# A change to a kernel

A Trainium2 kernel in raw Bass. Each change is traced through the code before it is run; then its result is given, and at the end why.

## The inputs

From the reference program:

~~~python
kernel_name = 'mk_early_fusion_d1_tok_img1024_r4_38bcdd'
~~~

The reference program's inputs, by name, type and shape:

~~~text
x: float32 [64, 3, 84, 84]
txt: float32 [64, 77, 256]
L0_tok_W: float32 [768, 256]
L0_attn_Wq: float32 [256, 256]
L0_attn_Wk: float32 [256, 256]
L0_attn_Wv: float32 [256, 256]
L0_attn_gq: float32 [16]
L0_attn_gk: float32 [16]
L0_attn_Wo: float32 [256, 256]
L0_attn_bo: float32 [256]
L0_attn_ln_w: float32 [256]
L0_attn_ln_b: float32 [256]
L0_ffn_Wg: float32 [256, 8]
L0_ffn_W1: float32 [8, 256, 1024]
L0_ffn_b1: float32 [8, 1024]
L0_ffn_W2: float32 [8, 1024, 256]
L0_ffn_b2: float32 [8, 256]
~~~

## The kernel

This version passes the check below. Parts that the changes do not touch are left out, as marked.

~~~python
from contextlib import ExitStack
import numpy as np
import concourse.bass as bass
from concourse import mybir
F32 = mybir.dt.float32
BF16 = mybir.dt.bfloat16
I32 = mybir.dt.int32
U32 = mybir.dt.uint32
ALU = mybir.AluOpType
ACT = mybir.ActivationFunctionType
AX = mybir.AxisListType
P = 128
B, C_IN, IMG, PATCH = 64, 3, 84, 16
GRID = IMG // PATCH
N_PATCH = GRID * GRID
N_TXT = 77
N = N_PATCH + N_TXT
D = 256
KC = D // P
FLAT = C_IN * PATCH * PATCH
FLATC = FLAT // P
TOKENS = B * N
HEADS, HD = 16, 16
THRESH, SHARP = 0.29514, 15.0
LN_EPS, NORM_EPS = 1e-05, 1e-12
E, F = 8, 1024
FC = F // P
CAP = 2 * 2 * TOKENS // E
PAIR = 2
# ... lines 30 to 35 stand in the diff
GATE_AT, OUT_AT, BIASES = 2 * D, 2 * D + 2 * HEADS, 2 * D + 2 * HEADS + D
WCH = 1024
WCHUNKS = 2 * E * KC
TILE, PARTS = 256, 2
FULL, HALVES = 50, 9
TILES = FULL + HALVES
assert 2 * FULL + HALVES == 2 * TOKENS // P + E - 1 and HALVES >= E
CENTRE = TOKENS
ROWS = 2 * TOKENS
# ... lines 45 to 49 left out
    def __init__(self, eng, sem, per_round=0):
        self.eng, self.sem, self.n, self.base, self.per_round = eng, sem, 0, 0, per_round
    def mark(self, ins):
        self.n += 1
        return ins.then_inc(self.sem, 1)
    def settle(self):
        self.eng.wait_ge(self.sem, self.base + self.n)
    def do(self, ins):
        self.mark(ins)
        self.settle()
# ... lines 60 to 64 left out
    at = steps.n if steps else 0
# ... lines 66 to 72 left out
        steps.base, steps.n = 0, at + steps.per_round * rounds
    for s in range(loop_from + unroll * rounds, total):
        slot(s, s % unroll, known(s))
def wait_before_dma(eng, past, *waits):
    values = [v if isinstance(v, int) else eng.to_reg(v) for _, v in waits]
    eng.wait_ge(*past)
    for (sem, _), value in zip(waits, values):
        eng.wait_ge(sem, value)
def in_turn(steps, *chains):
    left = [(chain, 0) for chain in chains]
    while left:
        going = []
        for chain, last in left:
# ... lines 86 to 89 left out
        left = going
# ... lines 91 to 94 left out
        yield steps.mark(nc.vector.scalar_tensor_tensor(out=t, in0=t, scalar=-0.5, in1=x, op0=ALU.mult, op1=ALU.mult))
        last = nc.vector.scalar_tensor_tensor(out=y, in0=t, scalar=1.5, in1=y, op0=ALU.add, op1=ALU.mult)
        yield steps.mark(last) if n < NEWTON_ROUNDS - 1 else last.then_inc(done, 1)
def prepare_and_tokenise(nc, m, dram):
    DEPTH, LOADS = 4, -(-B * N_PATCH // P)
    width = lambda c: min(P, B * N_PATCH - P * c)
    with ExitStack() as ctx:
        sb = lambda n, s, d: ctx.enter_context(nc.sbuf_tensor(n, s, d))
        sem = lambda n: ctx.enter_context(nc.semaphore(n))
# ... lines 104 to 117 left out
        bias = sb("bias", [P, E * D // P], F32)
# ... lines 119 to 125 left out
        ps_tok = [ctx.enter_context(nc.psum_tensor(f"ps_tok{i}", [P, 512], F32)) for i in range(2)]
        ps_bias = ctx.enter_context(nc.psum_tensor("ps_bias", [P, 512], F32))
# ... lines 128 to 224 left out
        def _(dve):
# ... lines 226 to 281 left out
            for c in range(1, LOADS):
# ... lines 283 to 294 left out
                    copy_constants()
                if c == 10:
# ... lines 297 to 372 stand in the diff
        pb = lambda n: ctx.enter_context(nc.psum_tensor(n, [P, 512], F32))
        h = sb("h", [P, 2, PAIR, D], F32)
# ... lines 375 to 378 left out
        inv = sb("inv", [P, 2, NCOLS], F32)
        inv_t = sb("inv_t", [P, NCOLS], F32)
# ... lines 381 to 386 stand in the diff
        odd_qT = sb("odd_qT", [P, PAIR, KC, N], F32)
        ln_scale = sb("ln_scale", [P, PAIR], F32)
        ln_undo = sb("ln_undo", [P, RING, PAIR], F32)
        x2_shift = sb("x2_shift", [P, PAIR], F32)
# ... lines 391 to 397 left out
        h2 = sb("h2", [P, 2, PAIR, D], F32)
        x2T = sb("x2T", [P, PAIR, KC, N], F32)
        w_stage = sb("w_stage", [P, 2, WCH], F32)
        logits = sb("logits", [P, GB, E], F32)
        mask1 = sb("mask1", [P, GB, E], F32)
        mask2 = sb("mask2", [P, GB, E], F32)
        ex = sb("ex", [P, GB, E], F32)
        sg = sb("sg", [P, 2, GB, E], F32)
        top = sb("top", [P, GB, 8], F32)
# ... lines 407 to 413 stand in the diff
        bT, bQK0, bQK1, bV, bKT, bC = [pb(n) for n in ("bT", "bQK0", "bQK1", "bV", "bKT", "bC")]
        bS = ctx.enter_context(nc.psum_tensor("bS", [P, 2, 512], F32))
        bQK = [bQK0, bQK1]
        xT_ps = bT[:, 0:PAIR * KC * N].rearrange("p (b k n) -> p b k n", b=PAIR, k=KC)
# ... lines 418 to 430 stand in the diff
        block = ctx.enter_context(nc.Block())
        late = lambda x, n: x >= n
        def known(s):
            return lambda lag, count: 0 <= s - lag < count
# ... lines 435 to 440 stand in the diff
        def txt_of(s):
            v = dram["txt"].rearrange("(g b) n d -> g n b d", b=PAIR)
            return v[bass.ds(s, 1)].rearrange("o n b d -> (o n) b d")
        def rows_of(t, s):
            v = t[0:TOKENS, :].rearrange("(g b n) d -> g n b d", b=PAIR, n=N)
            return v[bass.ds(s, 1)].rearrange("o n b d -> (o n) b d")
        @block.sync
        def _(sp):
# ... lines 449 to 453 left out
            def slot(s, k, ok):
                o = s - OUT
                if ok(0, SLOTS):
                    if late(s, 2):
                        sp.wait_ge(q["w_hi_ready"], s - 1)
                        sp.wait_ge(q["w_lo_ready"], s - 1)
                    sp.dma_start(w_stage[:, s % 2], dram["w_ffn"][bass.ds(s, 1)].rearrange("o p c -> p (o c)")).then_inc(w_loaded[s % 2], 16)
                if ok(OUT, SLOTS):
                    sp.wait_ge(q["h2_ready"], o + 1)
                    sp.dma_start(rows_of(dram["out"], o), h2[0:N, o % 2]).then_inc(out_stored[o % 2], 16)
                if ok(OUT - 1, SLOTS):
# ... lines 465 to 471 stand in the diff
            run(sp, slot)
# ... lines 473 to 478 stand in the diff
                for b in range(PAIR):
                    for kc in range(KC):
                        mm = nc.tensor.transpose(xT_ps[:, b, kc, :], src[0:N, b, kc * P:(kc + 1) * P], m.ident_f[0:N, 0:N])
                mm.then_inc(done, 1)
            def product(out, at, b, hi, lo, cols, first=True):
                parts = [(x, w, kc) for kc in range(KC) for x, w in ((0, hi), (1, hi), (0, lo))]
                for i, (x, w, kc) in enumerate(parts):
                    mm = nc.tensor.matmul(out, x1T[:, at, b, x, kc, :], w[:, kc, cols], start=first and i == 0, stop=i == len(parts) - 1,
                                          skip_group_check=not first)
                return mm
            def exact(out, lhsT, b, w, cols, first=True):
# ... lines 490 to 504 stand in the diff
                def turn(b):
                    n = 2 * a + b
                    pe.wait_ge(q["qn_ready"], n + 1)
                    if late(n, 1):
                        pe.wait_ge(q["qkT_ready"], n)
                    for c in range(2 * KC):
                        mm = nc.tensor.transpose(qkT_ps[:, c, :], qn[0:N, b, c * P:(c + 1) * P], m.ident_f[0:N, 0:N])
                    mm.then_inc(q["qkT_done"], 1)
# ... lines 513 to 526 left out
                def collapse(pair, b):
# ... lines 528 to 538 left out
                    for c in range(KC):
                        for odd in range(2):
                            for j in range(4):
                                mm = nc.tensor.matmul(bC[32 * j:32 * j + 32, c * N:(c + 1) * N], v_pad[0:N, b, 4 * c + j, odd:odd + 2, :].rearrange("n x d -> n (x d)"),
                                                      sig[0:N, b, j // 2, j % 2, 2 * c + odd, :], start=odd == 0, stop=odd == 1, skip_group_check=True)
                    mm.then_inc(q["col_done"], 1)
                def project_qk(b):
                    if b == 0:
                        pe.wait_ge(q["x1T_hi"], p + 1)
# ... lines 548 to 555 stand in the diff
                    n = 2 * p + b
                    if late(n, 1):
# ... lines 558 to 561 left out
                    nc.tensor.matmul(bV[0:N, D:D + 2 * HEADS], m.ones[:, 0:N], m.bias_rows[:, GATE_AT:OUT_AT], start=False, stop=True,
                                     skip_group_check=True).then_inc(q["v_done"], 1)
# ... lines 564 to 567 left out
                if ok(1, SLOTS):
                    pe.wait_ge(q["x1_ready"], s)
                    if ok(ROUTE + 1, SLOTS):
                        pe.wait_ge(q["lg_read"], r)
# ... lines 572 to 581 stand in the diff
                        pe.wait_ge(q["h2_ready"], o)
                    nc.tensor.matmul(bV[0:N, :], m.ones[:, 0:N], m.bias_rows[:, OUT_AT:BIASES].unsqueeze(1).to_broadcast([P, PAIR, D]), start=True, stop=False,
                                     skip_group_check=True)
                    pe.wait_ge(q["c_ready"], 2 * o + 2)
                    for b in range(PAIR):
                        mm = exact(bV[0:N, b * D:(b + 1) * D], cT, b, m.w_out, slice(0, D), first=False)
                    mm.then_inc(q["wo_done"], 1)
# ... lines 589 to 596 left out
                if has_r:
                    pe.wait_ge(q["x2_ready"], r + 1)
# ... lines 599 to 605 stand in the diff
                    scores(a, 1, 1)
                if has_r:
                    pe.wait_ge(q["x2T_ready"], r + 1)
                    for b in range(PAIR):
                        mm = exact(lg_ps[0:N, b * E:(b + 1) * E], x2T, b, m.w_gate, slice(0, E))
                    mm.then_inc(q["lg_done"], 1)
# ... lines 612 to 617 left out
        def _(act):
            def slot(s, k, ok):
# ... lines 620 to 648 left out
                def squares_of(b):
# ... lines 650 to 653 left out
                    nc.scalar.activation(qk_sq[0:N, b], bQK[b][0:N, :], ACT.Square).then_inc(q["sq_ready"], 1)
                def keep_x2(b):
# ... lines 656 to 665 stand in the diff
                if has_o:
                    keep_gates(o, 1)
# ... lines 668 to 671 left out
                if ok(1, SLOTS):
                    act.wait_ge(q["x1T_done"], s)
# ... lines 674 to 692 left out
                if ok(ROUTE, SLOTS):
                    r = s - ROUTE
                    act.wait_ge(q["x2T_done"], r + 1)
# ... lines 696 to 698 left out
                if has_p:
                    keep_v(0)
                if has_a:
# ... lines 702 to 711 stand in the diff
        def _(pool):
# ... lines 713 to 736 stand in the diff
            v = nc.vector
            dve.wait_ge(q["pad_zero"], 1)
# ... lines 739 to 793 stand in the diff
                now, was = inv[0:N, k % 2], inv[0:N, (k + 1) % 2]
                def normalise(b):
                    if late(p, 1):
                        dve.wait_ge(q["qkT_done"], 2 * p + b - 1)
                    v.tensor_tensor(qn[0:N, b].rearrange("n (h d) -> n h d", d=HD), bQK[b][0:N, :].rearrange("n (h d) -> n h d", d=HD),
                                    now[:, NQK + b * 2 * HEADS:NQK + (b + 1) * 2 * HEADS].unsqueeze(2).to_broadcast([N, 2 * HEADS, HD]),
                                    ALU.mult).then_inc(q["qn_ready"], 1)
# ... lines 801 to 823 left out
                if has_a:
                    st.settle()
                    v.tensor_copy(gate_q[0:N], gate[0:N, :, 0:HEADS].unsqueeze(3).to_broadcast([N, PAIR, HEADS, HD])).then_inc(q["gate_q_ready"], 1)
                    v.tensor_tensor(gate[0:N, :, HEADS:], gate[0:N, :, HEADS:], ln_undo[0:N, a % RING].unsqueeze(2).to_broadcast([N, PAIR, HEADS]),
                                    ALU.mult).then_inc(q["gate_ready"], 1)
# ... lines 829 to 831 left out
                    for b in range(PAIR):
                        ins = v.tensor_tensor(
                            v_pad[0:N, b, :, 0:3:2, :], vg[0:N, b, 0:D].rearrange("n (j u d) -> n j u d", u=2, d=HD),
                            gate[0:N, b, HEADS:].rearrange("n (j u) -> n j u", u=2).unsqueeze(3).to_broadcast([N, HALF, 2, HD]), ALU.mult)
                    ins.then_inc(q["vgate_ready"], 1)
                if ok(1, SLOTS):
# ... lines 838 to 845 stand in the diff
                if has_o:
                    dve.wait_ge(q["wo_done"], o + 1)
                    dve.wait_ge(q["h_again_loaded"], 32 * (o + 1))
# ... lines 849 to 875 left out
                if has_p:
                    sum_squares(1)
                    st.settle()
                    st.mark(v.tensor_scalar(squares[0:N, NQK:NV2], squares[0:N, NQK:NV2], NORM_EPS * NORM_EPS, None, ALU.max))
# ... lines 880 to 890 stand in the diff
                in_turn(st, *chains)
                if ok(0, SLOTS) or has_p or has_o:
                    dve.wait_ge(q["inv_ready"], s + 1)
                if has_o:
                    if late(o, 1):
                        dve.wait_ge(q["x2_ready"], o)
                    v.scalar_tensor_tensor(out=x2_shift[0:N], in0=mv[0:N, 1, :, 0], scalar=-1.0, in1=now[:, NV2:NV1],
                                           op0=ALU.mult, op1=ALU.mult).then_inc(q["x2_shift_ready"], 1)
                if ok(0, SLOTS):
                    st.mark(v.tensor_tensor(ln_undo[0:N, s % RING], now[:, NR2:NCOLS], squares[0:N, NR2:NCOLS], ALU.mult))
                    st.mark(v.tensor_tensor(ln_scale[0:N], now[:, NV1:NR2], now[:, NR2:NCOLS], ALU.mult))
# ... lines 902 to 909 stand in the diff
                if ok(0, SLOTS):
                    st.settle()
                    if late(s, 1):
                        dve.wait_ge(q["x1T_done"], s)
                    for b in range(PAIR):
                        ins = v.tensor_scalar(x1[0:N, b], h[0:N, s % 2, b], mv[0:N, 0, b, 0:1], ln_scale[0:N, b:b + 1], ALU.subtract, ALU.mult)
                    ins.then_inc(q["x1_ready"], 1)
# ... lines 917 to 926 stand in the diff
    LOOP_FROM, UNROLL = 4, 2
    with ExitStack() as ctx:
        sb = lambda n, s, d: ctx.enter_context(nc.sbuf_tensor(n, s, d))
# ... lines 930 to 936 stand in the diff
        to_id = sb("to_id", [P, 2, PARTS], U32)
        weight = sb("weight", [P, 2, PARTS], F32)
        x = sb("x", [P, 2, PARTS, D], F32)
# ... lines 940 to 943 left out
        y = sb("y", [P, 2, PARTS, D], F32)
        bX = pb("bX")
        bH = [pb(f"bH{i}") for i in range(FC // 2)]
# ... lines 947 to 955 stand in the diff
        def run(eng, steps, slot):
            slots(eng, steps, slot, LOOP_FROM, UNROLL, (FULL - LOOP_FROM) // UNROLL, TOTAL)
# ... lines 958 to 961 left out
        def info(eng, which, t, top):
            return eng.value_load(m.tile_info[0:1, which, bass.ds(t, 1)], min_val=0, max_val=top)
        def uses(s, k, each):
            return (s - k % 2) * (each // 2) + each
        def gathers(s, k):
            if isinstance(s, int):
                return 16 * sum(row_parts(t) for t in range(s % 2, s + 1, 2))
            return uses(s, k, 16 * PARTS)
        @block.sync
        def _(sp):
# ... lines 972 to 983 stand in the diff
        def _(pool):
            nc.gpsimd.memset(b2_rows[:], 0.0).then_inc(q["b2_zero"], 1)
            def add(d, k, h):
                before = [(q["added"], 16 * (parts_before(d) + h))] if h or late(d, 1) else []
                wait_before_dma(pool, (q["b2_in"], 16), *([] if h else [(q["y_ready"], d + 1)]), *before)
                nc.gpsimd.indirect_dma_start(dram["out"], bass.IndirectOffsetOnAxis(ap=to_id[:, k % 2, h:h + 1], axis=0),
                                             y[:, k % 2, h], None, compute_op=ALU.add).then_inc(q["added"], 16)
# ... lines 991 to 1070 left out
            st = Steps(dve, q["dve_steps4"], FFN_STEPS)
# ... lines 1072 to 1121 left out
    wide = lambda x: np.broadcast_to(np.asarray(x).reshape(1, -1), (P, np.size(x)))
# ... lines 1123 to 1134 left out
        "tile_no": wide(np.arange(TILES)),
# ... lines 1136 to 1138 left out
class Kept:
    def __init__(self, nc, ctx):
        sb = lambda n, s, d: ctx.enter_context(nc.sbuf_tensor(n, s, d))
# ... lines 1142 to 1148 left out
        self.b1 = sb("b1", [P, E * FC], F32)
        self.tri = sb("tri", [P, P], BF16)
# ... lines 1151 to 1156 stand in the diff
        at = {}
        col = 0
        for name, width in CONSTS.items():
            at[name] = self.consts[:, col:col + width]
            col += width
        self.ident_f, self.tri_f, self.rev_e, self.index_e = at["ident_f"], at["tri_f"], at["rev_e"], at["index_e"]
        self.sign, self.centre, self.centre_e = at["sign"], at["centre"], at["centre_e"]
        self.first_tokens, self.pos_p, self.away = at["first_tokens"], at["pos_p"], at["away"]
        self.below, self.tile_no, self.odd = at["below"], at["tile_no"], at["odd"]
def build(nc, dram):
    dram = dict(dram)
    dram["tok"] = nc.dram_tensor("tok_rows", [B * N_PATCH, D], F32, kind="Internal").ap()
    dram["bias_parts"] = nc.dram_tensor("bias_part_rows", [3, E * D], BF16, kind="Internal").ap()
    dram["xln"] = nc.dram_tensor("xln_rows", [TOKENS, D], F32, kind="Internal").ap()
    dram["table"] = nc.dram_tensor("table_rows", [E * ROWS, 2], F32, kind="Internal").ap()
# ... lines 1172 to 1183 left out
    rows = lambda w: w.reshape(KC, P, -1).transpose(1, 0, 2)
    w1 = a["L0_ffn_W1"].reshape(E * KC, P, F)
    w2 = a["L0_ffn_W2"].reshape(E * 2, 4, P, D).transpose(0, 2, 1, 3).reshape(E * 2, P, 4 * D)
# ... lines 1187 to 1206 left out
    dram = {k[3:]: nc.dram_tensor(k, v.shape, mybir.dt.from_np(v.dtype), kind="ExternalInput").ap() for k, v in arrays.items()}
# ... lines 1208 to 1211 left out
~~~

## The check

Each version is built for the chip and then run in the instruction-level simulator with its race detector on. The run must end, and the outputs must be finite and agree with the reference within bounds. A version can fail by a data race, a semaphore race, a deadlock, NaN or inf, wrong values, a read of memory that it has not written, or a refusal by the build. The simulator fills memory that was never written with NaN and refuses most reads of bytes that still belong to an earlier tile. The race detector takes semaphore waits and drains, with what follows from them, as order. Queue order serves between TensorE's matmuls and transposes, except in the row-tile case below; on another engine it does not order a compute instruction's write after an earlier compute instruction's read, whatever the distance. It also counts as data races, when nothing orders them, two engines on one PSUM bank and 32-partition quadrant, reads included; two matmuls from different row tiles of one tiling mode into one bank and quadrant; and two Pool instructions in which different Q7 cores both read or both write the same 16 partitions, the cores being counted from each operand's start partition. A wait on an engine's compute instruction covers its earlier compute instructions. Most reads of SBUF or PSUM bytes last written under another tensor's name are refused, padding included.

## Change 1, to the kernel above

~~~diff
--- before.py
+++ after.py
@@ -30,6 +30,8 @@
 SLOTS = B // PAIR
 GROUP = 4
 GB = GROUP * PAIR
+SIZES = [GROUP] * 6 + [2, 2, 2, 1, 1]
+assert sum(SIZES) == SLOTS
 BIAS_PARTS = 3
 HALF = HEADS // 2
 QKV = 2 * D + D + 2 * HEADS
@@ -297,76 +299,99 @@
                     project_biases()
             split_bias_rows()
             st.settle()
-def plan_tiles(nc, m, st, small, large):
+def plan_tiles(nc, m, st, small, large, planned):
     v = nc.vector
     taken = [0]
     def room(width):
         taken[0] += width
         return small[:, taken[0] - width:taken[0]]
-    first, second, count, halves, full, begin, end, v_start, v_left, rest = [room(E) for _ in range(10)]
-    whole_i = room(E).bitcast(I32)
-    before = room(E * E).rearrange("p (a b) -> p a b", a=E)
+    first, second, count, halves, full, shift_in, rest = [room(E) for _ in range(7)]
+    whole_i, pairs_i = [room(E).bitcast(I32) for _ in range(2)]
+    before = [room(E * E).rearrange("p (a b) -> p a b", a=E) for _ in range(2)]
+    begin, end, v_start, v_left = [[room(E) for _ in range(2)] for _ in range(4)]
     any_, expert, start, left, rows = [room(TILES) for _ in range(5)]
-    own, other = [large[:, i * TILES * E:(i + 1) * TILES * E].rearrange("p (t e) -> p t e", e=E) for i in range(2)]
+    work = [[large[i][:, 0:FULL * E] for i in range(4)], [room(HALVES * E) for _ in range(4)]]
     n1, n2 = m.placed[:, 0:E], m.placed[:, E:2 * E]
-    def share(x, shift):
-        st.do(v.tensor_scalar(whole_i, x, float((1 << shift) - 1), None, ALU.add) if shift == HALF_BITS else v.tensor_copy(whole_i, x))
-        st.do(v.tensor_scalar(whole_i, whole_i, shift, None, ALU.arith_shift_right))
-    def queue(counts):
-        st.do(v.tensor_tensor(before, m.below.rearrange("p (a b) -> p a b", a=E), counts.unsqueeze(1).to_broadcast([P, E, E]), ALU.mult))
-        st.do(v.tensor_reduce(begin, before, AX.X, ALU.add))
-        st.do(v.tensor_tensor(end, begin, counts, ALU.add))
-    def assign(tiles, size):
+    def queue(i, counts):
+        yield st.mark(v.tensor_tensor(before[i], m.below.rearrange("p (a b) -> p a b", a=E), counts.unsqueeze(1).to_broadcast([P, E, E]), ALU.mult))
+        yield st.mark(v.tensor_reduce(begin[i], before[i], AX.X, ALU.add))
+        yield st.mark(v.tensor_tensor(end[i], begin[i], counts, ALU.add))
+    def assign(i, tiles, size, from_start, from_left):
         n = tiles.stop - tiles.start
         t_of = m.tile_no[:, 0:n].unsqueeze(2).to_broadcast([P, n, E])
         over = lambda ap: ap.unsqueeze(1).to_broadcast([P, n, E])
-        mine, work = own[:, tiles], other[:, tiles]
-        st.do(v.tensor_tensor(mine, t_of, over(begin), ALU.is_ge))
-        st.do(v.tensor_tensor(work, t_of, over(end), ALU.is_ge))
-        st.do(v.tensor_tensor(mine, mine, work, ALU.subtract))
-        st.do(v.scalar_tensor_tensor(out=v_start, in0=begin, scalar=float(-size), in1=v_start, op0=ALU.mult, op1=ALU.add))
-        st.do(v.scalar_tensor_tensor(out=v_left, in0=begin, scalar=float(size), in1=v_left, op0=ALU.mult, op1=ALU.add))
-        st.do(v.tensor_reduce(any_[:, tiles], mine, AX.X, ALU.add))
-        for value, out in ((m.index_e, expert), (v_start, start), (v_left, left)):
-            st.do(v.tensor_tensor(work, mine, over(value), ALU.mult))
-            st.do(v.tensor_reduce(out[:, tiles], work, AX.X, ALU.add))
-        st.do(v.tensor_tensor(rows[:, tiles], m.tile_no[:, 0:n], any_[:, tiles], ALU.mult))
-        st.do(v.tensor_scalar(rows[:, tiles], rows[:, tiles], float(size), None, ALU.mult))
-    HALF_BITS = P.bit_length() - 1
-    st.do(v.tensor_scalar(first, n1, float(CAP), None, ALU.min))
-    st.do(v.tensor_scalar(second, n1, -1.0, float(CAP), ALU.mult, ALU.add))
-    st.do(v.tensor_tensor(second, second, n2, ALU.min))
-    st.do(v.tensor_scalar(second, second, 0.0, None, ALU.max))
-    st.do(v.tensor_tensor(count, first, second, ALU.add))
-    share(count, HALF_BITS)
-    st.do(v.tensor_copy(halves, whole_i))
-    share(halves, 1)
-    st.do(v.tensor_copy(full, whole_i))
-    queue(full)
-    st.do(v.tensor_scalar(begin, begin, float(FULL), None, ALU.min))
-    st.do(v.tensor_scalar(end, end, float(FULL), None, ALU.min))
-    st.do(v.tensor_tensor(full, end, begin, ALU.subtract))
-    st.do(v.tensor_tensor(v_start, m.centre_e, first, ALU.subtract))
-    st.do(v.tensor_copy(v_left, count))
-    assign(slice(0, FULL), TILE)
-    st.do(v.scalar_tensor_tensor(out=halves, in0=full, scalar=-2.0, in1=halves, op0=ALU.mult, op1=ALU.add))
-    queue(halves)
-    st.do(v.tensor_scalar(rest, full, float(TILE), None, ALU.mult))
-    st.do(v.tensor_tensor(v_start, m.centre_e, first, ALU.subtract))
-    st.do(v.tensor_tensor(v_start, v_start, rest, ALU.add))
-    st.do(v.tensor_tensor(v_left, count, rest, ALU.subtract))
-    assign(slice(FULL, TILES), P)
-    st.do(v.tensor_tensor(start, start, rows, ALU.add))
-    st.do(v.tensor_tensor(left, left, rows, ALU.subtract))
-    for h in range(PARTS):
-        st.do(v.tensor_tensor(m.valid[:, :, h], left, m.pos_p[:, h:h + 1].to_broadcast([P, TILES]), ALU.is_gt))
-    st.do(v.tensor_copy(m.tile_info[:, 0, :], expert))
-    st.do(v.tensor_copy(m.tile_info[:, 1, :], start))
+        mine, w1, w2, w3 = [w.rearrange("p (t e) -> p t e", e=E) for w in work[i]]
+        st.mark(v.scalar_tensor_tensor(out=v_start[i], in0=begin[i], scalar=float(-size), in1=from_start, op0=ALU.mult, op1=ALU.add))
+        st.mark(v.scalar_tensor_tensor(out=v_left[i], in0=begin[i], scalar=float(size), in1=from_left, op0=ALU.mult, op1=ALU.add))
+        st.mark(v.tensor_tensor(mine, t_of, over(begin[i]), ALU.is_ge))
+        yield st.mark(v.tensor_tensor(w1, t_of, over(end[i]), ALU.is_ge))
+        yield st.mark(v.tensor_tensor(mine, mine, w1, ALU.subtract))
+        st.mark(v.tensor_reduce(any_[:, tiles], mine, AX.X, ALU.add))
+        st.mark(v.tensor_tensor(w2, mine, over(v_start[i]), ALU.mult))
+        st.mark(v.tensor_tensor(w3, mine, over(v_left[i]), ALU.mult))
+        yield st.mark(v.tensor_tensor(w1, mine, over(m.index_e), ALU.mult))
+        st.mark(v.scalar_tensor_tensor(out=rows[:, tiles], in0=m.tile_no[:, 0:n], scalar=float(size), in1=any_[:, tiles], op0=ALU.mult, op1=ALU.mult))
+        st.mark(v.tensor_reduce(start[:, tiles], w2, AX.X, ALU.add))
+        st.mark(v.tensor_reduce(left[:, tiles], w3, AX.X, ALU.add))
+        yield st.mark(v.tensor_reduce(expert[:, tiles], w1, AX.X, ALU.add))
+        st.mark(v.tensor_tensor(start[:, tiles], start[:, tiles], rows[:, tiles], ALU.add))
+        yield st.mark(v.tensor_tensor(left[:, tiles], left[:, tiles], rows[:, tiles], ALU.subtract))
+        st.mark(v.tensor_copy(m.tile_info[:, 0, tiles], expert[:, tiles]))
+        v.tensor_copy(m.tile_info[:, 1, tiles], start[:, tiles]).then_inc(planned, 1)
+        for h in range(PARTS):
+            ins = st.mark(v.tensor_tensor(m.valid[:, tiles, h], left[:, tiles], m.pos_p[:, h:h + 1].to_broadcast([P, n]), ALU.is_gt))
+        yield ins
+    def full_tiles():
+        yield from assign(0, slice(0, FULL), TILE, shift_in, count)
+    def half_tiles():
+        yield st.mark(v.tensor_tensor(full, end[0], begin[0], ALU.subtract))
+        st.mark(v.tensor_scalar(rest, full, float(TILE), None, ALU.mult))
+        yield st.mark(v.scalar_tensor_tensor(out=halves, in0=full, scalar=-2.0, in1=halves, op0=ALU.mult, op1=ALU.add))
+        st.mark(v.tensor_tensor(first, shift_in, rest, ALU.add))
+        st.mark(v.tensor_tensor(second, count, rest, ALU.subtract))
+        yield from queue(1, halves)
+        yield from assign(1, slice(FULL, TILES), P, first, second)
+    half_bits = P.bit_length() - 1
+    yield True
+    st.mark(v.tensor_scalar(first, n1, float(CAP), None, ALU.min))
+    yield st.mark(v.tensor_scalar(second, n1, -1.0, float(CAP), ALU.mult, ALU.add))
+    st.mark(v.tensor_tensor(shift_in, m.centre_e, first, ALU.subtract))
+    yield st.mark(v.scalar_tensor_tensor(out=second, in0=second, scalar=0.0, in1=n2, op0=ALU.max, op1=ALU.min))
+    yield st.mark(v.tensor_tensor(count, first, second, ALU.add))
+    yield st.mark(v.tensor_scalar(whole_i, count, float(P - 1), None, ALU.add))
+    yield st.mark(v.tensor_scalar(whole_i, whole_i, half_bits, None, ALU.arith_shift_right))
+    st.mark(v.tensor_copy(halves, whole_i))
+    yield st.mark(v.tensor_scalar(pairs_i, whole_i, 1, None, ALU.arith_shift_right))
+    yield st.mark(v.tensor_copy(full, pairs_i))
+    yield from queue(0, full)
+    st.mark(v.tensor_scalar(begin[0], begin[0], float(FULL), None, ALU.min))
+    yield st.mark(v.tensor_scalar(end[0], end[0], float(FULL), None, ALU.min))
+    left_over = [(full_tiles(), steps_now(st)), (half_tiles(), steps_now(st))]
+    while left_over:
+        going = []
+        for chain, last in left_over:
+            st.eng.wait_ge(st.sem, st.base + last)
+            if next(chain, None) is not None:
+                going.append((chain, st.n))
+        left_over = going
+        yield True
+def steps_now(st):
+    return st.n
 def fusion_attention(nc, m, dram):
-    PROJ, ATT, OUT, ROUTE, PLACE = 2, 3, 4, 5, 10
-    TOTAL = SLOTS + PLACE
+    PROJ, ATT, OUT, ROUTE = 2, 3, 4, 5
     RING = GROUP
-    CHOOSE_AT, PLACE_AT = (PLACE - 1) % RING, PLACE % RING
+    groups = [(sum(SIZES[:i]), n) for i, n in enumerate(SIZES)]
+    choose_in = {first + n + ROUTE: (first, n) for first, n in groups}
+    place_in = {first + n + ROUTE + 1: (first, n) for first, n in groups}
+    TOTAL = max(place_in) + 1
+    LAST = SLOTS - 1
+    scatter_in = {s: [] for s in range(TOTAL)}
+    for placed_in, (first, n) in place_in.items():
+        per_slot = 1 if n == GROUP and first + n < SLOTS - 2 * GROUP else 2
+        for c in range(first, first + n):
+            scatter_in[placed_in + (c - first) // per_slot].append((c, first + n))
+    group_of = [i for i, n in enumerate(SIZES) for _ in range(n)]
+    cols_of = lambda first, n: slice(PAIR * (first % GROUP), PAIR * (first % GROUP + n))
     with ExitStack() as ctx:
         sb = lambda n, s, d: ctx.enter_context(nc.sbuf_tensor(n, s, d))
         sem = lambda n: ctx.enter_context(nc.semaphore(n))
@@ -381,6 +406,7 @@
         x1 = sb("x1", [P, PAIR, D], F32)
         x2 = sb("x2", [P, PAIR, D], F32)
         qk_sq = sb("qk_sq", [P, PAIR, 2 * D], F32)
+        qk4 = qk_sq.rearrange("p g (b c) -> p g b c", b=PAIR)
         x1T = sb("x1T", [P, 2, PAIR, 2, KC, N], BF16)
         qn = sb("qn", [P, PAIR, 2 * D], F32)
         qkT = sb("qkT", [P, PAIR, 2 * KC, N], F32)
@@ -407,7 +433,7 @@
         masks = sb("masks", [P, GB, 2, E], BF16)
         places = sb("places", [P, GB, 2, E], F32)
         entry = sb("entry", [P, GB, 2, 2], F32)
-        slot_f = sb("slot_f", [P, GB, 2], F32)
+        slot_f = top[:, :, 4:6]
         slot_i = sb("slot_i", [P, GB, 2], U32)
         sums = sb("sums", [P, 2 * E], F32)
         sig_bias = sb("sig_bias", [P, 1], F32)
@@ -418,13 +444,14 @@
         qkT_ps = bKT[:, 0:2 * KC * N].rearrange("p (c n) -> p c n", c=2 * KC)
         lg_ps = bT[:, 4 * N:4 * N + PAIR * E]
         W = 2 * E
-        rank_ps, count_ps = bQK1[:, 0:GB * W], bQK1[:, GB * W:(GB + 1) * W]
+        rank_ps, count_ps = lambda n: bQK1[:, 0:PAIR * n * W], lambda n: bQK1[:, GB * W:(GB + 1) * W]
         names = """x1_ready x1T_done x1T_hi x1T_lo qk_done v_done v_copied sq_ready inv_ready
             qn_ready qkT_done qkT_ready score_done sig_ready gate_ready gate_q_ready x2_shift_ready vgate_ready
             col_done cg_ready c_ready wo_done h2_ready x2_ready xln_stored x2T_done x2T_ready lg_done
-            lg_read masks_ready pos_done pos_read entry_ready scattered w_hi_ready w_lo_ready dve_steps2
-            pad_zero bias_set ex_ready sg_ready h_again_loaded""".split()
+            lg_read masks_ready pos_done pos_read entry_ready w_hi_ready w_lo_ready dve_steps2
+            pad_zero bias_set ex_ready sg_ready h_again_loaded planned""".split()
         q = {n: sem(n) for n in names}
+        scattered = [sem(f"scattered{i}") for i in range(len(SIZES))]
         h_loaded = [sem(f"h_loaded{i}") for i in range(2)]
         w_loaded = [sem(f"w_loaded{i}") for i in range(2)]
         out_stored = [sem(f"out_stored{i}") for i in range(2)]
@@ -435,6 +462,8 @@
         def run(eng, slot):
             for s in range(TOTAL):
                 slot(s, s % RING, known(s))
+        def rows_of_x2(g):
+            return x1 if g == LAST else x2
         def tok_of(s):
             v = dram["tok"].rearrange("(g b n) d -> g n b d", b=PAIR, n=N_PATCH)
             return v[bass.ds(s, 1)].rearrange("o n b d -> (o n) b d")
@@ -465,7 +494,7 @@
                     load(h_again, o + 1, q["h_again_loaded"])
                 if ok(OUT + 1, SLOTS):
                     sp.wait_ge(q["x2_ready"], o)
-                    sp.dma_start(rows_of(dram["xln"], o - 1), x2[0:N]).then_inc(q["xln_stored"], 16)
+                    sp.dma_start(rows_of(dram["xln"], o - 1), rows_of_x2(o - 1)[0:N]).then_inc(q["xln_stored"], 16)
                 if ok(-2, SLOTS):
                     sp.wait_ge(q["x1_ready"], s + 1)
                     load(h[:, s % 2], s + 2, h_loaded[s % 2])
@@ -473,6 +502,12 @@
             for i in range(2):
                 sp.wait_ge(out_stored[i], 16 * SLOTS // 2)
             sp.wait_ge(q["xln_stored"], 16 * SLOTS)
+            sp.wait_ge(q["planned"], 2)
+            starts = [first_row(sp, m, t, P * PARTS) for t in range(2)]
+            for i, n in enumerate(SIZES):
+                sp.wait_ge(scattered[i], 64 * n)
+            for t, start in enumerate(starts):
+                load_tab(sp, m, dram, start, t, PARTS)
         @block.tensor
         def _(pe):
             def transposes(src, done):
@@ -490,15 +525,16 @@
                 for kc in range(KC):
                     mm = nc.tensor.matmul(out, lhsT[:, b, kc, :], w[:, kc, cols], start=first and kc == 0, stop=kc == KC - 1, skip_group_check=not first)
                 return mm
-            def ranks():
-                mk = masks[0:N].rearrange("n b c e -> n (b c e)")
-                add = lambda out, lhs, rhs, first, last: nc.tensor.matmul(out, lhs, rhs, start=first, stop=last, skip_group_check=True)
-                add(rank_ps, m.tri[0:N, :], mk, True, False)
-                for back in range(1, GB):
-                    add(rank_ps[:, back * W:], m.ones[0:N, :], mk[:, 0:(GB - back) * W], False, back == GB - 1)
-                for b in range(GB):
-                    mm = add(count_ps, m.ones[0:N, :], mk[:, b * W:(b + 1) * W], b == 0, b == GB - 1)
-                mm.then_inc(q["pos_done"], GROUP)
+            def ranks(first, n):
+                nb = PAIR * n
+                mk = masks[0:N, cols_of(first, n)].rearrange("n b c e -> n (b c e)")
+                add = lambda out, lhs, rhs, start, stop: nc.tensor.matmul(out, lhs, rhs, start=start, stop=stop, skip_group_check=True)
+                add(rank_ps(n), m.tri[0:N, :], mk, True, False)
+                for back in range(1, nb):
+                    add(rank_ps(n)[:, back * W:], m.ones[0:N, :], mk[:, 0:(nb - back) * W], False, back == nb - 1)
+                for b in range(nb):
+                    mm = add(count_ps(n), m.ones[0:N, :], mk[:, b * W:(b + 1) * W], b == 0, b == nb - 1)
+                mm.then_inc(q["pos_done"], n)
             def slot(s, k, ok):
                 p, a, o, r = s - PROJ, s - ATT, s - OUT, s - ROUTE
                 has_p, has_a, has_o, has_r = ok(PROJ, SLOTS), ok(ATT, SLOTS), ok(OUT, SLOTS), ok(ROUTE, SLOTS)
@@ -548,8 +584,8 @@
                         pe.wait_ge(q["x1T_lo"], p + 1)
                     if late(p, 1):
                         pe.wait_ge(q["qn_ready"], 2 * p + b - 1)
-                    if b == 1 and k == PLACE_AT and ok(PLACE, SLOTS):
-                        pe.wait_ge(q["pos_read"], s - 1 - ROUTE)
+                    if b == 1 and s in place_in:
+                        pe.wait_ge(q["pos_read"], sum(place_in[s]))
                     nc.tensor.matmul(bQK[b][0:N, :], m.ones[:, 0:N], m.bias_rows[:, 0:GATE_AT], start=True, stop=False, skip_group_check=True)
                     product(bQK[b][0:N, :], p % 2, b, m.w_hi, m.w_lo, slice(0, 2 * D), first=False).then_inc(q["qk_done"], 1)
                 def project_v(b):
@@ -572,10 +608,13 @@
                     transposes(x1, q["x1T_done"])
                 if has_a:
                     scores(a, 0, 0)
-                if k == PLACE_AT and ok(PLACE, SLOTS):
-                    pe.wait_ge(q["masks_ready"], s - 1 - ROUTE)
+                if s in place_in:
+                    first, n = place_in[s]
+                    pe.wait_ge(q["masks_ready"], first + n)
                     pe.wait_ge(q["qn_ready"], 2 * min(p, SLOTS))
-                    ranks()
+                    if not has_p:
+                        pe.wait_ge(q["pos_read"], first)
+                    ranks(first, n)
                 if has_o:
                     pe.wait_ge(q["v_copied"], 2 * min(p, SLOTS))
                     if late(o, 1) and not has_p:
@@ -599,7 +638,7 @@
                     pe.wait_ge(q["x1T_lo"], min(s, SLOTS))
                     if late(r, 1):
                         pe.wait_ge(q["lg_read"], r)
-                    transposes(x2, q["x2T_done"])
+                    transposes(rows_of_x2(r), q["x2T_done"])
                 if has_p:
                     project_v(0)
                 if has_a:
@@ -656,10 +695,12 @@
                     n = o - 1
                     if b == 0:
                         act.wait_ge(q["x2_shift_ready"], n + 1)
-                        if late(n, 1):
+                        if n == LAST:
+                            act.wait_ge(q["x1T_done"], SLOTS)
+                        elif late(n, 1):
                             act.wait_ge(q["xln_stored"], 16 * n)
                             act.wait_ge(q["x2T_done"], n)
-                    ins = nc.scalar.activation(x2[0:N, b], h2[0:N, n % 2, b], ACT.Identity, bias=x2_shift[0:N, b:b + 1],
+                    ins = nc.scalar.activation(rows_of_x2(n)[0:N, b], h2[0:N, n % 2, b], ACT.Identity, bias=x2_shift[0:N, b:b + 1],
                                                scale=inv[0:N, (k + 1) % 2, NV2 + b:NV2 + b + 1])
                     if b == PAIR - 1:
                         ins.then_inc(q["x2_ready"], 1)
@@ -702,10 +743,12 @@
                     resonance(a, 1, 1)
                 if has_p:
                     keep_v(1)
-                if k == CHOOSE_AT and ok(PLACE - 1, SLOTS):
-                    act.wait_ge(q["ex_ready"], s - ROUTE)
-                    nc.scalar.activation(sg[0:N, 0], ex[0:N], ACT.Sigmoid)
-                    nc.scalar.activation(sg[0:N, 1], ex[0:N], ACT.Sigmoid, scale=-1.0).then_inc(q["sg_ready"], GROUP)
+                if s in choose_in:
+                    first, n = choose_in[s]
+                    cols = cols_of(first, n)
+                    act.wait_ge(q["ex_ready"], first + n)
+                    nc.scalar.activation(sg[0:N, 0, cols], ex[0:N, cols], ACT.Sigmoid)
+                    nc.scalar.activation(sg[0:N, 1, cols], ex[0:N, cols], ACT.Sigmoid, scale=-1.0).then_inc(q["sg_ready"], n)
             act.wait_ge(q["bias_set"], 1)
             run(act, slot)
         @block.gpsimd
@@ -713,24 +756,14 @@
             nc.gpsimd.memset(sig_bias[:], -THRESH * SHARP).then_inc(q["bias_set"], 1)
             nc.gpsimd.memset(v_pad[:], 0.0).then_inc(q["pad_zero"], 1)
             pool.wait_ge(q["pad_zero"], 1)
-            def scatter(c, k, ok, b):
-                if ok(PLACE, SLOTS):
-                    first = (k - PLACE) % RING
-                    wait_before_dma(pool, (q["pad_zero"], 1), (q["entry_ready"], c + (GROUP - first)))
-                    for i in range(2):
-                        nc.gpsimd.indirect_dma_start(dram["table"], bass.IndirectOffsetOnAxis(ap=slot_i[0:N, PAIR * first + b, i:i + 1], axis=0),
-                                                     entry[0:N, PAIR * first + b, i, :], None).then_inc(q["scattered"], 16)
             def slot(s, k, ok):
-                c = s - PLACE
-                if k != PLACE_AT:
-                    scatter(c, k, ok, 0)
-                if k != PLACE_AT:
-                    scatter(c, k, ok, 1)
-                if k == PLACE_AT:
-                    scatter(c, k, ok, 0)
-                    scatter(c, k, ok, 1)
+                for c, done in scatter_in[s]:
+                    wait_before_dma(pool, (q["pad_zero"], 1), (q["entry_ready"], done))
+                    for b in range(PAIR * (c % GROUP), PAIR * (c % GROUP + 1)):
+                        for i in range(2):
+                            nc.gpsimd.indirect_dma_start(dram["table"], bass.IndirectOffsetOnAxis(ap=slot_i[0:N, b, i:i + 1], axis=0),
+                                                         entry[0:N, b, i, :], None).then_inc(scattered[group_of[c]], 16)
             run(pool, slot)
-            pool.wait_ge(q["scattered"], 16 * 4 * SLOTS)
         @block.vector
         def _(dve):
             st = Steps(dve, q["dve_steps2"])
@@ -739,55 +772,62 @@
             st.mark(v.memset(squares[:], 1.0))
             st.mark(v.memset(inv[:], 1.0))
             st.settle()
-            wide = lambda ap: ap.to_broadcast([N, GB, E])
-            col = lambda i: top[0:N, :, i:i + 1]
-            def choose(x, mask, best):
-                iota = m.rev_e[0:N].unsqueeze(1).to_broadcast([N, GB, E])
+            def choose(x, mask, best, cols):
+                nb = cols.stop - cols.start
+                col = lambda i: top[0:N, cols, i:i + 1]
+                wide = lambda ap: ap.to_broadcast([N, nb, E])
+                iota = m.rev_e[0:N].unsqueeze(1).to_broadcast([N, nb, E])
                 yield st.mark(v.tensor_reduce(col(best), x, AX.X, ALU.max))
                 yield st.mark(v.tensor_tensor(mask, x, wide(col(best)), ALU.is_equal))
                 yield st.mark(v.tensor_tensor(mask, mask, iota, ALU.mult))
                 yield st.mark(v.tensor_reduce(col(2), mask, AX.X, ALU.max))
                 yield st.mark(v.tensor_tensor(mask, mask, wide(col(2)), ALU.is_equal))
-            def route():
-                L, M1, M2, X = logits[0:N], mask1[0:N], mask2[0:N], ex[0:N]
-                yield from choose(L, M1, 0)
+            def route(first, n):
+                cols = cols_of(first, n)
+                best = top[0:N, cols, 0:1].to_broadcast([N, PAIR * n, E])
+                L, M1, M2, X = logits[0:N, cols], mask1[0:N, cols], mask2[0:N, cols], ex[0:N, cols]
+                yield from choose(L, M1, 0, cols)
                 yield st.mark(v.scalar_tensor_tensor(out=X, in0=M1, scalar=-3.0e38, in1=L, op0=ALU.mult, op1=ALU.add))
-                yield from choose(X, M2, 1)
-                st.mark(v.tensor_copy(masks[0:N, :, 0, :], M1))
-                v.tensor_copy(masks[0:N, :, 1, :], M2).then_inc(q["masks_ready"], GROUP)
-                yield v.tensor_tensor(X, L, wide(col(0)), ALU.subtract).then_inc(q["ex_ready"], GROUP)
-            def read_ranks(done):
-                dve.wait_ge(q["pos_done"], done)
-                st.mark(v.tensor_copy(sums[:], count_ps))
-                v.tensor_tensor(places[0:N].rearrange("n b c e -> n b (c e)"), rank_ps[0:N, :].rearrange("n (b w) -> n b w", w=W),
-                                m.placed[0:N].unsqueeze(1).to_broadcast([N, GB, W]), ALU.add).then_inc(q["pos_read"], GROUP)
-            def place(s):
-                done = s - 1 - ROUTE
-                both = lambda ap: ap.rearrange("p (c e) -> p c e", c=2).unsqueeze(1).to_broadcast([N, GB, 2, E])
-                M2, EX = mask2[0:N], ex[0:N]
-                dve.wait_ge(q["sg_ready"], done)
-                st.mark(v.reciprocal(EX, sg[0:N, 1]))
-                dve.wait_ge(q["pos_read"], done)
+                yield from choose(X, M2, 1, cols)
+                st.mark(v.tensor_copy(masks[0:N, cols, 0, :], M1))
+                v.tensor_copy(masks[0:N, cols, 1, :], M2).then_inc(q["masks_ready"], n)
+                yield v.tensor_tensor(X, L, best, ALU.subtract).then_inc(q["ex_ready"], n)
+            def read_ranks(first, n):
+                nb = PAIR * n
+                dve.wait_ge(q["pos_done"], first + n)
+                st.mark(v.tensor_copy(sums[:], count_ps(n)))
+                v.tensor_tensor(places[0:N, cols_of(first, n)].rearrange("n b c e -> n b (c e)"), rank_ps(n)[0:N, :].rearrange("n (b w) -> n b w", w=W),
+                                m.placed[0:N].unsqueeze(1).to_broadcast([N, nb, W]), ALU.add).then_inc(q["pos_read"], n)
+            def place(first, n):
+                nb = PAIR * n
+                cols = cols_of(first, n)
+                col = lambda i: top[0:N, cols, i:i + 1]
+                both = lambda ap: ap.rearrange("p (c e) -> p c e", c=2).unsqueeze(1).to_broadcast([N, nb, 2, E])
+                M2, EX, PL, ids = mask2[0:N, cols], ex[0:N, cols], places[0:N, cols], m.token_id[0:N, cols]
+                dve.wait_ge(q["pos_read"], first + n)
                 st.mark(v.tensor_tensor(m.placed[:], m.placed[:], sums[:], ALU.add))
-                yield st.mark(v.tensor_tensor(places[0:N], places[0:N], both(m.sign[0:N]), ALU.mult))
-                st.mark(v.tensor_tensor(EX, EX, sg[0:N, 0], ALU.mult))
-                yield st.mark(v.tensor_tensor(places[0:N], places[0:N], both(m.centre[0:N]), ALU.add))
+                yield st.mark(v.tensor_tensor(PL, PL, both(m.sign[0:N]), ALU.mult))
+                dve.wait_ge(q["sg_ready"], first + n)
+                st.mark(v.reciprocal(EX, sg[0:N, 1, cols]))
+                yield st.mark(v.tensor_tensor(PL, PL, both(m.centre[0:N]), ALU.add))
+                st.mark(v.tensor_tensor(EX, EX, sg[0:N, 0, cols], ALU.mult))
+                yield st.mark(v.tensor_tensor(PL, PL, masks[0:N, cols], ALU.mult))
                 st.mark(v.tensor_reduce(col(2), EX, AX.X, ALU.add))
-                yield st.mark(v.tensor_tensor(places[0:N], places[0:N], masks[0:N], ALU.mult))
-                st.mark(v.tensor_tensor(EX, EX, M2, ALU.mult))
-                if late(s, PLACE + GROUP):
-                    dve.wait_ge(q["scattered"], 64 * (s - PLACE))
-                yield st.mark(v.tensor_reduce(slot_f[0:N], places[0:N], AX.X, ALU.add))
-                st.mark(v.tensor_reduce(col(3), EX, AX.X, ALU.add))
+                st.mark(v.tensor_tensor(M2, EX, M2, ALU.mult))
+                if first >= GROUP:
+                    before = group_of[first - GROUP]
+                    dve.wait_ge(scattered[before], 64 * SIZES[before])
+                yield st.mark(v.tensor_reduce(slot_f[0:N, cols], PL, AX.X, ALU.add))
+                st.mark(v.tensor_reduce(col(3), M2, AX.X, ALU.add))
                 st.mark(v.reciprocal(col(2), col(2)))
-                yield st.mark(v.tensor_copy(slot_i[0:N], slot_f[0:N]))
+                yield st.mark(v.tensor_copy(slot_i[0:N, cols], slot_f[0:N, cols]))
                 st.mark(v.tensor_scalar(col(6), col(2), 1e-9, None, ALU.add))
                 st.mark(v.tensor_tensor(col(3), col(3), col(2), ALU.mult))
-                yield st.mark(v.tensor_copy(entry[0:N, :, :, 0], m.token_id[0:N].unsqueeze(2).to_broadcast([N, GB, 2])))
+                yield st.mark(v.tensor_copy(entry[0:N, cols, :, 0], ids.unsqueeze(2).to_broadcast([N, nb, 2])))
                 yield st.mark(v.tensor_tensor(col(6), col(6), col(3), ALU.add))
-                st.mark(v.tensor_scalar(m.token_id[0:N], m.token_id[0:N], float(GB * N), None, ALU.add))
+                st.mark(v.tensor_scalar(ids, ids, float(GB * N), None, ALU.add))
                 yield st.mark(v.reciprocal(col(6), col(6)))
-                yield v.tensor_tensor(entry[0:N, :, :, 1], top[0:N, :, 2:4], col(6).to_broadcast([N, GB, 2]), ALU.mult).then_inc(q["entry_ready"], GROUP)
+                yield v.tensor_tensor(entry[0:N, cols, :, 1], top[0:N, cols, 2:4], col(6).to_broadcast([N, nb, 2]), ALU.mult).then_inc(q["entry_ready"], n)
             def slot(s, k, ok):
                 p, a, o, r = s - PROJ, s - ATT, s - OUT, s - ROUTE
                 has_p, has_a, has_o, has_r = ok(PROJ, SLOTS), ok(ATT, SLOTS), ok(OUT, SLOTS), ok(ROUTE, SLOTS)
@@ -838,8 +878,8 @@
                     dve.wait_ge(q["w_hi_ready"], s)
                     v.tensor_tensor(m.w_ffn_lo[:, bass.ds(s - 1, 1)].rearrange("p o c -> p (o c)"), w_stage[:, (s - 1) % 2],
                                     m.w_ffn_hi[:, bass.ds(s - 1, 1)].rearrange("p o c -> p (o c)"), ALU.subtract).then_inc(q["w_lo_ready"], 1)
-                if k == PLACE_AT and ok(PLACE, SLOTS):
-                    read_ranks(s - 1 - ROUTE)
+                if s in place_in:
+                    read_ranks(*place_in[s])
                 if ok(1, SLOTS):
                     dve.wait_ge(q["x1T_hi"], s)
                     v.tensor_tensor(x1T[:, (s - 1) % 2, :, 1], xT_ps, x1T[:, (s - 1) % 2, :, 0], ALU.subtract).then_inc(q["x1T_lo"], 1)
@@ -880,11 +920,15 @@
                 chains = []
                 if ok(0, SLOTS) or has_p or has_o:
                     chains.append(inverse_sqrt(nc, st, q["inv_ready"], now, squares[0:N], inv_t[0:N]))
-                if k == CHOOSE_AT and ok(PLACE - 1, SLOTS):
-                    dve.wait_ge(q["lg_read"], s - ROUTE)
-                    chains.append(route())
-                if k == PLACE_AT and ok(PLACE, SLOTS):
-                    chains.append(place(s))
+                if s in choose_in:
+                    dve.wait_ge(q["lg_read"], sum(choose_in[s]))
+                    chains.append(route(*choose_in[s]))
+                if s in place_in:
+                    chains.append(place(*place_in[s]))
+                if s == TOTAL - 1:
+                    dve.wait_ge(q["qkT_done"], 2 * SLOTS)
+                    chains.append(plan_tiles(nc, m, st, qn[:].rearrange("p b c -> p (b c)"),
+                                             [t[:, g].rearrange("p b c -> p (b c)") for t in (qk4, h) for g in range(2)], q["planned"]))
                 if has_a:
                     chains.append(first_context())
                 st.settle()
@@ -902,8 +946,8 @@
                 if has_p:
                     normalise(0)
                 if has_r:
-                    if k == CHOOSE_AT and ok(PLACE - 1, SLOTS):
-                        dve.wait_ge(q["ex_ready"], s - ROUTE)
+                    if s in choose_in:
+                        dve.wait_ge(q["ex_ready"], sum(choose_in[s]))
                     dve.wait_ge(q["lg_done"], r + 1)
                     at = slice(PAIR * ((k - ROUTE) % RING), PAIR * ((k - ROUTE) % RING + 1))
                     v.tensor_copy(logits[0:N, at], lg_ps[0:N, :].rearrange("n (b e) -> n b e", e=E)).then_inc(q["lg_read"], 1)
@@ -917,10 +961,11 @@
                 if has_p:
                     normalise(1)
             run(dve, slot)
-            dve.wait_ge(q["qkT_done"], 2 * SLOTS)
             st.settle()
-            plan_tiles(nc, m, st, qn[:].rearrange("p b c -> p (b c)"), qk_sq[:].rearrange("p b c -> p (b c)"))
-            st.settle()
+def first_row(eng, m, t, rows):
+    return eng.value_load(m.tile_info[0:1, 1, bass.ds(t, 1)], min_val=0, max_val=E * ROWS - rows)
+def load_tab(eng, m, dram, start, at, n):
+    eng.dma_start(m.tab[:, at, 0:n], dram["table"][bass.ds(start, P * n), :].rearrange("(h p) c -> p h c", p=P)).then_inc(m.tab_in[at], 16)
 def expert_tiles(nc, m, dram):
     UP, DOWN = 1, 2
     TOTAL = TILES + DOWN
@@ -930,7 +975,6 @@
         sem = lambda n: ctx.enter_context(nc.semaphore(n))
         pb = lambda n: ctx.enter_context(nc.psum_tensor(n, [P, 512], F32))
         b2_rows = sb("b2_rows", [P, E, D], BF16)
-        tab = sb("tab", [P, 2, PARTS, 2], F32)
         away = sb("away", [P, PARTS, 2], F32)
         kept = sb("kept", [P, 2, PARTS, 2], F32)
         from_id = sb("from_id", [P, 2, PARTS], U32)
@@ -947,9 +991,9 @@
         bY = [pb(f"bY{i}") for i in range(2)]
         x_ps = bX[:, :].rearrange("p (c n) -> p c n", c=KC)
         names = """b2_in b2_zero ids_ready weight_ready gathered0 gathered1 turned xT_hi xT_lo up_done gelu_ready act_ready
-            down_done y_ready added dve_steps4 tab_in0 tab_in1""".split()
+            down_done y_ready added dve_steps4""".split()
         q = {n: sem(n) for n in names}
-        tab_in = [q["tab_in0"], q["tab_in1"]]
+        tab, tab_in = m.tab, m.tab_in
         gathered = [q["gathered0"], q["gathered1"]]
         block = ctx.enter_context(nc.Block())
         late = lambda v, n: not isinstance(v, int) or v >= n
@@ -972,12 +1016,10 @@
             sp.wait_ge(q["b2_zero"], 1)
             sp.dma_start(b2_rows[0:BIAS_PARTS].rearrange("p e d -> p (e d)"), dram["bias_parts"]).then_inc(q["b2_in"], 16)
             def slot(s, k, ok):
-                if ok(0, TILES):
-                    if late(s, 2):
-                        sp.wait_ge(q["ids_ready"], s - 1)
+                if ok(0, TILES) and late(s, 2):
+                    sp.wait_ge(q["ids_ready"], s - 1)
                     n = row_parts(s)
-                    start = info(sp, 1, s, E * ROWS - P * n)
-                    sp.dma_start(tab[:, k % 2, 0:n], dram["table"][bass.ds(start, P * n), :].rearrange("(h p) c -> p h c", p=P)).then_inc(tab_in[k % 2], 16)
+                    load_tab(sp, m, dram, first_row(sp, m, s, P * n), k % 2, n)
             run(sp, None, slot)
             sp.wait_ge(q["added"], 16 * parts_before(TILES))
         @block.gpsimd
@@ -1151,6 +1193,8 @@
         self.ones = sb("ones", [P, P], BF16)
         self.token_id = sb("token_id", [P, GB], F32)
         self.placed = sb("placed", [P, 2 * E], F32)
+        self.tab = sb("tab", [P, 2, PARTS, 2], F32)
+        self.tab_in = [ctx.enter_context(nc.semaphore(f"tab_in{i}")) for i in range(2)]
         self.valid = sb("valid", [P, TILES, PARTS], F32)
         self.tile_info = sb("tile_info", [P, 2, TILES], I32)
         self.consts = sb("consts", [P, sum(CONSTS.values())], F32)
~~~

### Trace

1. The diff, in order.
   - SIZES is added: six groups of 4, then 2, 2, 2, 1, 1.
   - plan_tiles becomes a generator with two interleaved halves. Its scratch is qn (small) and qk_sq plus h (large). It increments `planned`.
   - choose_in, place_in, scatter_in, group_of and cols_of replace the PLACE constants.
   - qk4 is a view of qk_sq, and slot_f becomes top[:, :, 4:6].
   - rank_ps and count_ps take n. Semaphores scattered[11] and planned are added.
   - x2 of the last slot goes into x1 (SP, PE, ACT).
   - SP ends by reading tile_info and loading m.tab for tiles 0 and 1.
   - PE ranks, ACT sigmoid, Pool scatter and DVE route/place work on column ranges.
   - tab and tab_in move into Kept, and expert_tiles loads only from tile 2.

2. The schedule. The group firsts are 0, 4, 8, 12, 16, 20, 24, 26, 28, 30, 31, with sum 32 = SLOTS. choose_in is 9, 13, 17, 21, 25, 29, 31, 33, 35, 36, 37; place_in is 10, 14, 18, 22, 26, 30, 32, 34, 36, 37, 38; TOTAL = 39. For scatter, first 16 gives 20 < 24, one per slot at 26..29. First 20 gives two per slot at 30 and 31. Group 31 scatters at 38, inside range(39). Every key exists.

3. Do overlapping groups share columns? At s = 36, place(28,2) uses columns 0:4 and route(30,1) uses 4:6. At s = 37, place(30) uses 4:6 and route(31) uses 6:8. The slices of top, mask2, ex, masks, sg and logits are disjoint. The logits copy at s = 36 is r = 31, columns 6:8, and it waits ex_ready 31, which route(30) supplies earlier in the same slot.

4. bQK1. PE waits masks_ready first+n and qn_ready 2*min(p,32). At s = 32, project_qk(1) waits pos_read 24+2 = 26. At s = 34 (p = 32, no has_p), PE waits pos_read >= 26, which the group at 32 supplied. At 36, 37 and 38 the values are 28, 30, 31, each given by the previous read. So PE never writes the bank while DVE reads it. For n = 1, nb = 2: ranks occupy columns 0:32, one back step of width 16, and counts stay at 128:144. The count's start clears bits only after the rank sums are complete; the Trainium skill's PSUM page says the clear touches bits, not data.

5. Place hazards. The placed += sums step follows a pos_read wait, and pos_read's instruction comes after the sums write. EX is rewritten after sg_ready, so ACT has read ex. `M2 = EX*M2` destroys mask2, but PL uses masks, which is a copy, so no value is lost. Column 3 then sums M2 after a yield. slot_f sits in columns 4:6, while live columns are 2, 3 and 6. entry[...,0] is written two yields before ids is advanced by GB*N = 816, which is the four-slot period of each column. Values hold.

6. Reuse after scatter. `group_of[first - GROUP]` gives: first 24 and 26 → group 5, wait 256; 28 → group 6, wait 128; 30 and 31 → group 7 (slots 26, 27, columns 4:8), wait 128. Each covers the columns being rewritten, and each count is the full total of its semaphore, so no partial DMA completion can satisfy it. Pool waits entry_ready first+n, and the increments are n per group in order.

7. Does ACT overwrite sg while place still reads it? It waits ex_ready first+n; that DVE instruction follows the older place of the same columns, and a wait covers earlier instructions. On the forward side, place's sg_ready needs ACT from slot s-1, which needs DVE's route from s-1. There is no cycle.

8. The last x2 in x1. DVE last writes x1 at s = 31 and PE transposes it at s = 32. ACT writes at s = 36 (n = 31) after `act.wait_ge(q["x1T_done"], SLOTS)`, which carries the DVE write through PE's x1_ready wait. PE reads after x2_ready 32, and SP likewise. All three use rows_of_x2(31) = x1, and no later x1 write exists.

9. Scratch of plan_tiles. Small: 56 + 16 + 128 + 64 + 295 + 288 = 847 of 1024 floats. Large: 400 of 512 in each of qk_sq halves 0, 1 and h halves 0, 1. PE's reads of qn are closed by qkT_done 64. h's last load is for slot 31, consumed by DVE at s = 31. Any ACT use of qk_sq or h precedes the sg_ready 32 that place(31) waits on in its second round, well before assign writes there. Writes come first and under the same names.

10. Does the plan read placed too early at s = 38? place(31) is appended before plan. In round one place issues `m.placed += sums`, and plan only does `yield True`. The body of in_turn is partly left out; the printed pair (chain, last), and the same loop inside plan_tiles, record st.n after each turn, so plan's next turn waits past that add. By that form n1 is final when read.

11. Plan arithmetic. max(second, 0) then min with n2 equals the old order, because n2 >= 0. shift_in is centre_e − first, and first is overwritten only in half_tiles, yields after its last use. v_start = −256·begin + shift_in, as before. The halves use begin[1], v_start[1] and so on, so the interleaving shares only read-only inputs. In assign, w1 is reused after a yield, rows is ready a yield before start uses it, and tile_info and valid are written after another. Results equal the old ones.

12. The early tab load. SP waits planned 2, one increment from each assign, both after their tile_info writes. It then waits scattered[i] = 64*n for all 11 groups before load_tab, so the removed Pool wait is replaced. Tiles 0 and 1 are below FULL = 50, so n = 2 as before. tab_in[0] and tab_in[1] each get 16 from this, and tile 2 onward adds the rest, so the per-parity totals are unchanged. Tile 2's load still waits ids_ready 1. The semaphores and tab live in Kept, written under the name tab. The DVE wait in expert_tiles is left out, but its counts see the same sequence.

13. Legality and space. New operands are DVE forms on SBUF starting at partition 0. Pool touches no PSUM. SBUF grows by 32 bytes in Kept, with slot_f's 64 bytes gone from fusion. Twelve new semaphores net of one removed is modest.

14. Weighing. No fault stands. The riskiest new access is the plan's read of m.placed in the same slot as place(31), closed by the initial `yield True` and the wait on the recorded step count; next is x1's reuse, closed by the x1T_done wait. The forecast is a pass, with remaining doubt in the left-out lines.

Verdict before the run: it passes the check (chance of passing: 85 in 100).

### Result

The version passed the check.

## Why change 1 passed

A near version failed with a semaphore race:

~~~text
SemaphoreRace: DVE (I-11403) waits for semaphore $157 scattered >= 1408, which can be met by Pool (I-8048) (incremented it to 1296), Pool (I-8051) (incremented it to 1312), Pool (I-8054) (incremented it to 1328), Pool (I-8057) (incremented it to 1344), Pool (I-8062) (incremented it to 1360), Pool (I-8065) (incremented it to 1376), Pool (I-8068) (incremented it to 1392), Pool (I-8071) (incremented it to 1408) and also by Pool (I-8076) (incremented it to 1424), Pool (I-8079) (incremented it to 1440), Pool (I-8082) (incremented it to 1456), Pool (I-8085) (incremented it to 1472), Pool (I-8090) (incremented it to 1488), Pool (I-8093) (incremented it to 1504), Pool (I-8096) (incremented it to 152 [cut]
~~~

From that version to this one (the hunks that bear on the fault; one other is left out):

~~~diff
--- before.py
+++ after.py
@@ -391,4 +391,5 @@
         for c in range(first, first + n):
             scatter_in[placed_in + (c - first) // per_slot].append((c, first + n))
+    group_of = [i for i, n in enumerate(SIZES) for _ in range(n)]
     cols_of = lambda first, n: slice(PAIR * (first % GROUP), PAIR * (first % GROUP + n))
     with ExitStack() as ctx:
@@ -448,7 +449,8 @@
             qn_ready qkT_done qkT_ready score_done sig_ready gate_ready gate_q_ready x2_shift_ready vgate_ready
             col_done cg_ready c_ready wo_done h2_ready x2_ready xln_stored x2T_done x2T_ready lg_done
-            lg_read masks_ready pos_done pos_read entry_ready scattered w_hi_ready w_lo_ready dve_steps2
+            lg_read masks_ready pos_done pos_read entry_ready w_hi_ready w_lo_ready dve_steps2
             pad_zero bias_set ex_ready sg_ready h_again_loaded planned""".split()
         q = {n: sem(n) for n in names}
+        scattered = [sem(f"scattered{i}") for i in range(len(SIZES))]
         h_loaded = [sem(f"h_loaded{i}") for i in range(2)]
         w_loaded = [sem(f"w_loaded{i}") for i in range(2)]
@@ -760,5 +763,5 @@
                         for i in range(2):
                             nc.gpsimd.indirect_dma_start(dram["table"], bass.IndirectOffsetOnAxis(ap=slot_i[0:N, b, i:i + 1], axis=0),
-                                                         entry[0:N, b, i, :], None).then_inc(q["scattered"], 16)
+                                                         entry[0:N, b, i, :], None).then_inc(scattered[group_of[c]], 16)
             run(pool, slot)
         @block.vector
@@ -812,6 +815,7 @@
                 st.mark(v.tensor_reduce(col(2), EX, AX.X, ALU.add))
                 st.mark(v.tensor_tensor(M2, EX, M2, ALU.mult))
-                if first + n > GROUP:
-                    dve.wait_ge(q["scattered"], 64 * (first + n - GROUP))
+                if first >= GROUP:
+                    before = group_of[first - GROUP]
+                    dve.wait_ge(scattered[before], 64 * SIZES[before])
                 yield st.mark(v.tensor_reduce(slot_f[0:N, cols], PL, AX.X, ALU.add))
                 st.mark(v.tensor_reduce(col(3), M2, AX.X, ALU.add))
~~~

The riskiest place is the reuse of `slot_i` and `entry` columns while earlier scatters still read them. A group of two rewrites only half of the columns of the four-slot group before it, so it needs only part of the scatters already issued. The old kernel waited `64 * (s - PLACE)`, which was the whole issued total: the next group's scatters could not start until that same `place` signalled `entry_ready`.

In the near version `place(24, 2)` waits 64 * (24 + 2 - 4) = 1408, covering scatters through slot 21. Slots 22 and 23 belong to the same four-slot group and can already be issued, so the count can reach 64 * 24 = 1536. The message lists eight increments, 1296 to 1408, that meet the wait, and also 1424 onwards.

The passing version increments `scattered[group_of[c]]` and waits `64 * SIZES[before]`: for firsts 24 and 26 this is group 5, 256, the full total of its own semaphore. For 28 it is group 6, and for 30 and 31 group 7, 128 each. No increment outside the group touches that semaphore.

The deciding rule is in the message, and the Trainium skill's DMA page agrees: DMAs in flight that share a semaphore can fill a partial count early, since completion is not in issue order.

On a chip. No chip run of this version is shown, and a pass in the simulator leaves that open.

The trace in hindsight. Step 6 decided it: full totals per group, recounted as 256, 128 and 128. Step 13 is false twice. "Twelve new semaphores net of one removed": 11 `scattered` plus `planned` are 12 new, one old name goes, so 11 net, with `tab_in` moved. "New operands are DVE forms on SBUF": `rank_ps(n)` and `count_ps(n)` are bQK1 in PSUM, and PE and ACT operands are resliced too. Steps 10 and 12 leaned on left-out lines, part of the body of `in_turn` and a DVE wait; the pass settles both for the simulator. Step 14 ranks the `m.placed` read and `x1` above the scatter reuse, which is where the near version broke.

To carry over. When a regrouping makes a wait on DMA completions cover only part of the DMAs already issued on that semaphore, check whether the later ones can supply the count; a semaphore per group, waited to its full total, closes it.
